# A change to a kernel

A Trainium2 kernel in Tile. Each change is traced through the code before it is run; then its result is given, and at the end why.

## The inputs

From the reference program:

~~~python
kernel_name = 'mk_gnn_resnorm_d1_gnn_r8_36cd62'
_drawn_inputs = setup_inputs
def setup_inputs(seed: int=0):
    np.random.seed(seed)
    _w = jnp.asarray
    def _rec_inputs():
        import jax
        import jax.numpy as jnp
        _gk = jax.random.key(seed)
        x = -0.000202 + 1 * jax.random.normal(jax.random.fold_in(_gk, 1), (12500, 128), jnp.float32)
        _s = jax.random.randint(jax.random.fold_in(_gk, 2), (100000,), 0, 12500, jnp.int32)
        _d = jax.random.randint(jax.random.fold_in(_gk, 3), (100000,), 0, 12500, jnp.int32)
        _loop = jnp.arange(12500, dtype=jnp.int32)
        src = jnp.concatenate([_s, _d, _loop])
        dst = jnp.concatenate([_d, _s, _loop])
        _o = jnp.argsort(dst, stable=True)
        src = src[_o]
        dst = dst[_o]
        edge_attr_128 = -4.21973e-05 + 0.999841 * jax.random.normal(jax.random.fold_in(_gk, 11), (212500, 128), jnp.float32)
        return (x, src, dst, edge_attr_128)
    x, src, dst, edge_attr_128 = _rec_inputs()
    def _L0_gnn_setup():
        import jax, jax.numpy as jnp
        import numpy as np
        NUM_HEADS = 8
        BN_EPS = 1e-05
        ATTN_EPS = 1e-06
        key = jax.random.key(seed)
        N, E, D = (6250, 75000, 128)
        ks = jax.random.split(key, 7)
        s = 1.0 / np.sqrt(D).astype(np.float32)
        return {'x': jax.random.normal(ks[0], (N, D), jnp.float32), 'edge_attr': jax.random.normal(ks[1], (E, D), jnp.float32), 'WQ': jax.random.normal(ks[2], (D, D), jnp.float32) * s, 'WK': jax.random.normal(ks[3], (D, D), jnp.float32) * s, 'WV': jax.random.normal(ks[4], (D, D), jnp.float32) * s, 'WE': jax.random.normal(ks[5], (D, D), jnp.float32) * s, 'bn_gamma': jnp.ones((D,), jnp.float32), 'bn_beta': jnp.zeros((D,), jnp.float32), 'edge_index': jax.random.randint(ks[6], (2, E), 0, N, dtype=jnp.int32)}
    _L0_gnn_all = _L0_gnn_setup()
    _L0_gnn_in = {k: v for k, v in _L0_gnn_all.items() if k in ('WQ', 'WK', 'WV', 'WE', 'bn_gamma', 'bn_beta')}
    del _L0_gnn_all
    return {'x': x, 'src': src, 'dst': dst, 'edge_attr_128': edge_attr_128, 'L0_gnn_WQ': _L0_gnn_in['WQ'], 'L0_gnn_WK': _L0_gnn_in['WK'], 'L0_gnn_WV': _L0_gnn_in['WV'], 'L0_gnn_WE': _L0_gnn_in['WE'], 'L0_gnn_bn_gamma': _L0_gnn_in['bn_gamma'], 'L0_gnn_bn_beta': _L0_gnn_in['bn_beta']}
def setup_inputs(seed=0):
    import zlib
    import numpy as np
    out = dict(_drawn_inputs(seed))
    spreads = {'L0_gnn_bn_gamma': (1.0, 0.2), 'L0_gnn_bn_beta': (0.0, 0.1)}
    factors = {}
    for name, (base, spread) in spreads.items():
        noise = np.random.default_rng([zlib.crc32(name.encode()), seed]).standard_normal(out[name].shape)
        drawn = base * np.exp(spread * noise) if base else spread * noise
        out[name] = jnp.asarray(drawn.astype(out[name].dtype))
    for name, factor in factors.items():
        out[name] = (out[name] * factor).astype(out[name].dtype)
    return out
~~~

## The kernel

This version passes the check below.

~~~python
from contextlib import ExitStack
import concourse.bass as bass
import concourse.tile as tile
from concourse import mybir
from concourse.bass import ds
from concourse._compat import with_exitstack
F32 = mybir.dt.float32
BF16 = mybir.dt.bfloat16
I32 = mybir.dt.int32
AF = mybir.ActivationFunctionType
OP = mybir.AluOpType
AX = mybir.AxisListType
ET = mybir.EngineType
P = 128
H = 8
DH = 16
W = P + H
G = 8
U = 4
WN = 64
CH = 512
NSLOT = 8
NX = 8
EARLY = 4
RUN = 64
ROWS = 8
FIRST_ROW = 5
ROW_LAG = 3
LAST = [3, 2]
def plan(N, T):
    n, r = divmod(T - sum(LAST), U)
    sizes = [U] * n + [r] * (r > 0) + list(LAST)
    assert n > 1 and len(sizes) % 2 == 0
    starts = [sum(sizes[:g]) for g in range(len(sizes))]
    cuts = list(range(0, N - 64, CH)) + [N - 64, N]
    due = {}
    thr = [0.0] * len(sizes)
    for j, c in enumerate(cuts[1:]):
        need = (c + (64 if c < N - CH else 24)) * T
        g = next((g for g, t in enumerate(starts) if t * N >= need), None)
        if g is not None:
            due.setdefault(g, []).append(j)
            thr[g] = float(c)
    return sizes, starts, cuts, due, thr
def row_groups(sizes):
    span = P // ROWS + ROW_LAG
    return [2 * g for g in range(max(FIRST_ROW + span, NX), sizes.count(U) // 2, P // ROWS)]
@with_exitstack
def gnn_kernel(
    ctx: ExitStack,
    tc: tile.TileContext,
    x: bass.AP,
    xT: bass.AP,
    src: bass.AP,
    rsrc: bass.AP,
    dst: bass.AP,
    dstb: bass.AP,
    eaT: bass.AP,
    wq: bass.AP,
    wk: bass.AP,
    wv: bass.AP,
    we: bass.AP,
    gamma: bass.AP,
    beta: bass.AP,
    thr: bass.AP,
    out: bass.AP,
    slow_only: bool = False,
):
    nc = tc.nc
    N, D = out.shape
    T = src.shape[1]
    NW = dstb.shape[1]
    usizes, ustarts, cuts, due, _ = plan(N, T)
    NG = NW // 2
    sizes = [usizes[2 * g] + usizes[2 * g + 1] for g in range(NG)]
    starts = [ustarts[2 * g] for g in range(NG)]
    NCH = len(cuts) - 1
    assert D == P and NW == len(usizes)
    ctx.enter_context(tc.manual_schedule())
    consts = ctx.enter_context(tc.tile_pool(name="consts", bufs=1))
    dram = ctx.enter_context(tc.tile_pool(name="dram", bufs=1, space=bass.MemoryType.DRAM))
    rows = ctx.enter_context(tc.tile_pool(name="rows", bufs=1))
    lps = ExitStack()
    wp = lps.enter_context(tc.tile_pool(name="work", bufs=2))
    psp = lps.enter_context(tc.tile_pool(name="psum", bufs=1, space=bass.MemoryType.PSUM))
    kvd = dram.tile([N, 2 * P], F32, name="kvd")
    relT = dram.tile([T, P], BF16, name="relT")
    small_ps = psp.tile([P, 4, P], F32, name="ps_m", bufs=1)
    sum_ps = psp.tile([P, 4 * P], F32, name="ps_a", bufs=1)
    iota_ps = sum_ps[:, W:W + P]
    def exp_ps(g):
        c = W + P + (g % 2) * G * H
        return sum_ps[:, c:c + G * H].rearrange("p (t h) -> p t h", h=H)
    nxg = min(NX, sum(k == G for k in sizes))
    srcs = consts.tile([P, T], I32, name="srcs")
    nc.scalar.dma_start(srcs[:, :nxg * G], src[:, :nxg * G])
    w_kv = consts.tile([P, 2 * P], F32, name="w_kv")
    nc.sync.dma_start(w_kv[:, :P], wk)
    nc.sync.dma_start(w_kv[:, P:], wv)
    hx = consts.tile([P, N + P], F32, name="hx")
    cut = RUN * U
    loaded = [0]
    def load_xT(upto):
        while loaded[0] < min(upto, N):
            c = loaded[0]
            n = min(512 if c < 1024 else 1024, N - c)
            nc.sync.dma_start(hx[:, c:c + n], xT[:, c:c + n])
            loaded[0] += n
    load_xT(1024)
    base_i = consts.tile([P, NW], I32, name="base_i")
    rel_i = consts.tile([P, T], I32, name="rel_i")
    rel = rel_i.bitcast(F32)
    w_q = consts.tile([P, P], F32, name="w_q")
    w_e = consts.tile([P, P], F32, name="w_e")
    gb = consts.tile([P, 2], F32, name="gb")
    def load_rest():
        nc.scalar.dma_start(base_i, bass.AP(tensor=dstb.tensor, offset=dstb.offset, ap=[[0, P], [1, NW]]))
        nc.scalar.dma_start(rel_i[:, :cut], dst[:, :cut])
        nc.scalar.dma_start(row_ids, rsrc)
        nc.scalar.dma_start(w_q, wq)
        nc.scalar.dma_start(w_e, we)
        nc.scalar.dma_start(srcs[:, nxg * G:cut], src[:, nxg * G:cut])
    def load_last():
        nc.scalar.dma_start(rel_i[:, cut:], dst[:, cut:])
        nc.scalar.dma_start(srcs[:, cut:], src[:, cut:])
        nc.scalar.dma_start(gb[:, 0:1], gamma)
        nc.scalar.dma_start(gb[:, 1:2], beta)
    io_i = wp.tile([P, 4, P], I32, name="xt", bufs=2)[:, 0, :]
    nc.gpsimd.iota(io_i, pattern=[[1, P]], base=0, channel_multiplier=0)
    pi_i = consts.tile([P, 1], I32, name="pi_i")
    nc.gpsimd.iota(pi_i, pattern=[[0, 1]], base=0, channel_multiplier=1)
    iota = consts.tile([P, P], F32, name="iota")
    nc.vector.tensor_copy(iota, io_i)
    nc.vector.tensor_copy(iota_ps, io_i)
    piota = consts.tile([P, 1], F32, name="piota")
    nc.vector.tensor_copy(piota, pi_i)
    ident = consts.tile([P, P], F32, name="ident")
    nc.vector.tensor_scalar(ident, iota, piota, None, op0=OP.is_equal)
    wiota = consts.tile([P, 1], F32, name="wiota")
    nc.vector.tensor_copy(wiota[:WN], piota[:WN])
    nc.vector.tensor_scalar(wiota[WN:], piota[WN:], float(-WN), None, op0=OP.add)
    cent = consts.tile([P, P], F32, name="cent")
    nc.vector.tensor_scalar(cent, ident, -1.0 / P, None, op0=OP.add)
    ones = consts.tile([P, 1], F32, name="ones")
    nc.vector.memset(ones, 1.0)
    ones_row = consts.tile([1, P], F32, name="ones_row")
    nc.vector.memset(ones_row, 1.0)
    eps = consts.tile([P, 1], F32, name="eps")
    nc.vector.memset(eps, 1e-5)
    nc.vector.memset(hx[:, N:], 0.0)
    stats = consts.tile([P, NCH, 6], F32, name="stats")
    KV, XG, SLOT, PAIR = {}, {}, {}, {}
    free = list(range(NSLOT))
    pending = list(range(nxg, NG))
    table = [False]
    steady = [False]
    def slot(i):
        return rows.tile([P, 2 * G * P], F32, name=f"slot{i}")
    def kv_view(g, t):
        SLOT[g] = t[0]
        v = t[1].rearrange("p (g d) -> p g d", d=2 * P)
        KV[g] = lambda a, b, c, n=P: (v[:, a:b, c:c + n] if g not in by_row or b < G else
                                      by_row[g][:, :, c:c + n])
    def gather(out, table, e):
        return nc.gpsimd.indirect_dma_start(out=out, out_offset=None, in_=table,
                                            in_offset=bass.IndirectOffsetOnAxis(ap=srcs[:, e:e + 1], axis=0))
    queued = []
    def pace(step):
        if queued:
            f, *a = queued.pop(0)
            tc.add_manual_dep(f(*a).ins, step.ins.name,
                              mybir.DependencyInfo(mybir.DependencyClass.Sync, mybir.DependencyReason.DATA),
                              reason="pace")
    by_row = {w // 2: None for w in row_groups(usizes)}
    fill = {}
    for k, g in enumerate(by_row):
        for i in range(P // ROWS):
            fill[g - ROW_LAG - P // ROWS + i] = (g, k, i)
    row_ids = consts.tile([P // ROWS, len(by_row) * ROWS], I32, name="row_ids")
    def parts(g, a, b):
        return [(a, b - 1), (b - 1, b)] if g in by_row and b == G else [(a, b)]
    def fetch_rows(g, k, i):
        if i == 0:
            by_row[g] = rows.tile([P, 1, 2 * P], F32, name="byrow", bufs=2)
        _, ids = nc.values_load_multi_w_load_instructions(
            row_ids[i:i + 1, k * ROWS:(k + 1) * ROWS], engines=(ET.SP,), min_val=0, max_val=N - 1,
            skip_runtime_bounds_check_because="node ids")
        for p, r in enumerate(ids, i * ROWS):
            nc.sync.dma_start(by_row[g][p:p + 1, 0, :], kvd[ds(r, 1), :])
    def load_kv():
        while free and pending and table[0]:
            g = pending.pop(0)
            i = free.pop(0)
            kv_view(g, (i, slot(i)))
            for j in range(sizes[g] - (g in by_row)):
                queued.append((gather, KV[g](j, j + 1, 0, 2 * P).rearrange("p a d -> p (a d)"), kvd,
                               starts[g] + j))
            while len(queued) > (G - 1 if steady[0] else 0):
                f, *a = queued.pop(0)
                f(*a)
    for g in range(nxg):
        if g % 2 == 0:
            PAIR[g // 2] = free.pop(0)
            t = slot(PAIR[g // 2])
        XG[g] = t[:, (g % 2) * G * P:(g % 2 + 1) * G * P].rearrange("p (g d) -> p g d", d=P)
        for j in range(G):
            queued.append((gather, XG[g][:, j, :], x, g * G + j))
    for _ in range(11):
        f, *a = queued.pop(0)
        f(*a)
    turn = [0]
    def evac(o, i, act=None):
        turn[0] += 1
        if act or (act is None and turn[0] % 2):
            return nc.scalar.activation(o, i, AF.Copy)
        return nc.vector.tensor_copy(o, i)
    def wide():
        t = psp.tile([P, 4, P], F32, name=("ps_e", "ps_q")[turn[0] % 2], bufs=2)
        return t.rearrange("p (a b) d -> p a (b d)", b=2)
    def turned():
        return psp.tile([P, 4, P], F32, name="ps_t", bufs=2)
    XT = {}
    def turn_x(g, a, act=None):
        XT[g, a] = wp.tile([P, 4, P], F32, name="xt", bufs=2)
        ps = turned()
        for j in range(4):
            nc.tensor.transpose(ps[:, j, :], XG[g][:, a + j, :], ident)
        evac(XT[g, a], ps, act)
    def project(g, a, ps_kv, act=None):
        for c in (0, 2):
            ps = ps_kv()
            for j in (0, 1):
                nc.tensor.matmul(ps[:, j, :], XT[g, a][:, c + j, :], w_kv, start=True, stop=True)
            evac(KV[g](a + c, a + c + 2, 0, 2 * P), ps, act)
        if a and (g % 2 or g == nxg - 1):
            free.append(PAIR[g // 2])
            load_kv()
    def within(f, g):
        if 0 <= g < NG:
            f(g)
    runs = []
    for w, k in enumerate(usizes):
        if runs and runs[-1][2] == k and runs[-1][1] - runs[-1][0] < RUN:
            runs[-1][1] = w + 1
        else:
            runs.append([w, w + 1, k])
    def vw(a, r):
        return a[:, ustarts[r[0]]:ustarts[r[0]] + (r[1] - r[0]) * r[2]].rearrange("p (g k) -> p g k", k=r[2])
    def bc(a, r):
        return a[:, r[0]:r[1], None].to_broadcast([P, r[1] - r[0], r[2]])
    base_f = consts.tile([P, NW], F32, name="base_f")
    lim = consts.tile([P, NW], F32, name="lim")
    keep = consts.tile([P, NG], F32, name="keep")
    carry = consts.tile([P, NG], F32, name="carry")
    def locate():
        nc.vector.tensor_copy(base_f, base_i)
        nc.vector.tensor_sub(lim[:, :NW - 1], base_f[:, 1:], base_f[:, :NW - 1])
        nc.vector.memset(lim[:, NW - 1:], float(P))
        of = lim.rearrange("p (g h) -> p g h", h=2)
        for h in (0, 1):
            r = slice(h * WN, (h + 1) * WN)
            nc.vector.tensor_scalar(keep[r], of[r, :, h], wiota[r], None, op0=OP.is_gt)
            nc.vector.tensor_scalar(carry[r], of[r, :, h], wiota[r], None, op0=OP.is_equal)
        nc.vector.tensor_scalar(lim, lim, WN - 0.5, None, op0=OP.min)
    def place(r):
        nc.vector.tensor_copy(vw(rel, r), vw(rel_i, r))
        nc.vector.tensor_tensor(vw(rel, r), vw(rel, r), bc(base_f, r), op=OP.subtract)
        end = ustarts[r[0]] + (r[1] - r[0]) * r[2]
        for t in range(ustarts[r[0]], end, P):
            n = min(P, end - t)
            ps = small_ps[:, 3, :]
            nc.tensor.transpose(ps[:n], rel[:, t:t + n], ident)
            row = wp.tile([P, P], BF16, name="relrow", bufs=2)
            nc.vector.tensor_copy(row[:n], ps[:n])
            nc.scalar.dma_start(relT[t:t + n, :], row[:n])
    RB = {}
    def load_rel(g):
        RB[g] = wp.tile([P, U * P], BF16, name="rb", bufs=3)
        for h in (0, 1):
            t, n = ustarts[2 * g + h], usizes[2 * g + h]
            nc.sync.dma_start(RB[g][h * WN:(h + 1) * WN, :n * P],
                              bass.AP(tensor=relT.tensor, offset=relT.offset + t * P, ap=[[0, WN], [1, n * P]]))
    mv = consts.tile([P, 2], F32, name="mv")
    ab = consts.tile([P, 2], F32, name="ab")
    def norm_factors():
        nc.vector.bn_aggr(mv, stats)
        nc.scalar.activation(ab[:, 0:1], mv[:, 1:2], AF.Sqrt, bias=eps)
        nc.vector.reciprocal(ab[:, 0:1], ab[:, 0:1])
        nc.vector.tensor_mul(ab[:, 0:1], ab[:, 0:1], gb[:, 0:1])
        nc.vector.tensor_mul(ab[:, 1:2], ab[:, 0:1], mv[:, 0:1])
        nc.vector.tensor_sub(ab[:, 1:2], gb[:, 1:2], ab[:, 1:2])
    warm = consts.tile([P, 1], F32, name="warm")
    bad = consts.tile([P, len(runs) + 1], F32, name="bad")
    bad_i = consts.tile([1, 1], I32, name="bad_i")
    def check(i):
        if i < len(runs):
            tmp = wp.tile([P, 4, P], F32, name="xt", bufs=2).rearrange("p a b -> p (a b)")[:, :RUN * U] \
                .rearrange("p (g k) -> p g k", k=U)
            r = runs[i]
            v = tmp[:, :r[1] - r[0], :r[2]]
            nc.vector.tensor_tensor(v, vw(rel, r), bc(lim, r), op=OP.is_gt)
            nc.vector.scalar_tensor_tensor(v, vw(rel, r), 0.0, v, op0=OP.is_lt, op1=OP.add,
                                           accum_out=bad[:, i:i + 1])
        elif i == len(runs):
            t, thr_s = (wp.tile([P, 4, P], F32, name="xt", bufs=2).rearrange("p a b -> p (a b)")[0:1, :NW]
                        for _ in range(2))
            assert NW <= 4 * P
            nc.sync.dma_start(thr_s, thr)
            nc.vector.memset(bad[:, i:], 0.0)
            nc.vector.tensor_tensor(t, base_f[0:1, :], thr_s, op=OP.is_lt)
            nc.vector.tensor_reduce(bad[0:1, i:], t, axis=AX.X, op=OP.add)
        elif i == len(runs) + 1:
            t = wp.tile([P, 1], F32, name="bad1", bufs=1)
            nc.vector.tensor_reduce(t, bad, axis=AX.X, op=OP.add)
            if slow_only:
                nc.vector.memset(t, 1.0)
            ps = small_ps[:, 3, :]
            nc.tensor.matmul(ps[0:1, 0:1], t, ones, start=True, stop=True)
            nc.vector.tensor_copy(bad_i, ps[0:1, 0:1])
    B4 = 4 * P
    NY = -(-N // B4)
    XR = {}
    todo = list(range(NY))
    def width(i):
        return min(B4, N - i * B4)
    def load_x():
        t = slot(free.pop(0))
        for k in range(4):
            if todo:
                i = todo.pop(0)
                XR[i] = t[:, k * B4:(k + 1) * B4]
                nc.sync.dma_start(XR[i][:, :width(i)], xT[:, i * B4:i * B4 + width(i)])
    EA, OH, OT, Q3, XW, BASE, MSG, QE, OS, AT, AGG, WT, PW = ({} for _ in range(13))
    def nt(g):
        return sizes[g]
    def halves(g):
        return [(0, usizes[2 * g]), (usizes[2 * g], nt(g))]
    def load(g):
        n = nt(g)
        EA[g] = wp.tile([P, G, P], F32, name="ea", bufs=3)
        nc.sync.dma_start(EA[g][:, :n, :].rearrange("p a b -> p (a b)"),
                          eaT[:, starts[g] * P:(starts[g] + n) * P])
    def project_main(g):
        half = [rows.tile([P, 4, 2 * P], F32, name="t", bufs=4) for _ in range(2)]
        KV[g] = lambda a, b, c, n=P: half[a // 4][:, a % 4:a % 4 + b - a, c:c + n]
        turn_x(g, 0, True)
        turn_x(g, 4, True)
        yield
        for a in (0, 4):
            project(g, a, lambda: turned().rearrange("p (a b) d -> p a (b d)", b=2), True)
            yield
    def q_window(g):
        _, BASE[g] = nc.values_load_multi_w_load_instructions(
            base_i[0:1, 2 * g:2 * g + 2], engines=(ET.Activation,), min_val=0, max_val=N,
            skip_runtime_bounds_check_because="node ids")
        XW[g] = wp.tile([P, P], F32, name="xw", bufs=7)
        for h in (0, 1):
            nc.scalar.activation(XW[g][:, h * WN:(h + 1) * WN], hx[:, ds(BASE[g][h], WN)], AF.Copy)
    def onehot(g):
        n, m = usizes[2 * g], usizes[2 * g + 1]
        t = wp.tile([P, U * P + U * WN], F32, name="oh", bufs=2)
        one = t[:, :n * P].rearrange("p (a b) -> p a b", b=P)
        two = t[:, U * P:U * P + m * WN].rearrange("p (a b) -> p a b", b=WN)
        OH[g] = [one[:, j, :] for j in range(n)] + [two[:, j, :] for j in range(m)]
        r = rel[:, starts[g]:starts[g] + nt(g)]
        nc.vector.tensor_tensor(one, iota_ps[:, None, :].to_broadcast([P, n, P]),
                                r[:, :n, None].to_broadcast([P, n, P]), op=OP.is_equal)
        nc.vector.tensor_scalar(one[:, :, WN], r[:, :n], lim[:, 2 * g:2 * g + 1], None, op0=OP.is_equal)
        pace(nc.vector.tensor_tensor(two, iota_ps[:, None, :WN].to_broadcast([P, m, WN]),
                                     r[:, n:, None].to_broadcast([P, m, WN]), op=OP.is_equal))
    def turned_onehot(g):
        OT[g] = wp.tile([P, U * P], BF16, name="ot", bufs=2)
        if usizes[2 * g] == usizes[2 * g + 1] == U:
            nc.vector.tensor_scalar(OT[g], RB[g], wiota, None, op0=OP.is_equal)
        else:
            for h in (0, 1):
                r, m = slice(h * WN, (h + 1) * WN), usizes[2 * g + h] * P
                nc.vector.tensor_scalar(OT[g][r, :m], RB[g][r, :m], wiota[r], None, op0=OP.is_equal)
    PQ, QR = {}, {}
    def q_mm(g):
        PQ[g] = small_ps[:, g % 2, :]
        nc.tensor.matmul(PQ[g], XW[g], w_q, start=True, stop=True)
    def q_hi(g):
        Q3[g] = wp.tile([P, 3, P], BF16, name="q3", bufs=2)
        nc.scalar.activation(Q3[g][:, 0, :], PQ[g], AF.Copy, scale=0.25)
    def q_mid(g):
        QR[g] = wp.tile([P, P], F32, name="qr", bufs=1)
        nc.vector.scalar_tensor_tensor(QR[g], PQ[g], 0.25, Q3[g][:, 0, :], op0=OP.mult, op1=OP.subtract)
        nc.scalar.activation(Q3[g][:, 1, :], QR[g], AF.Copy)
    def q_lo(g):
        nc.vector.tensor_sub(Q3[g][:, 2, :], QR[g], Q3[g][:, 1, :])
    def ehqe(g):
        QE[g], WT[g] = [], []
        for h, (a, b) in enumerate(halves(g)):
            eh = psp.tile([P, U * P], F32, name="ps_e", bufs=2)[:, :(b - a) * P]
            qe = psp.tile([P, U * P], F32, name="ps_q", bufs=2)[:, :(b - a) * P]
            nc.tensor.matmul(eh, w_e, EA[g][:, a:b, :].rearrange("p a b -> p (a b)"), start=True, stop=True)
            r = slice(h * WN, (h + 1) * WN)
            for k in range(3):
                nc.tensor.matmul(qe, Q3[g][r, k, :], OT[g][r, :(b - a) * P], start=(k == 0), stop=(k == 2))
            QE[g].append(qe)
            t = wp.tile([P, U * P], F32, name="wt", bufs=2)
            nc.scalar.activation(t[:, :(b - a) * P], eh, AF.Copy)
            WT[g].append(t)
    def both(g, h):
        a, b = halves(g)[h]
        t = WT[g][h][:, :(b - a) * P]
        pace(nc.vector.tensor_tensor(t, t, QE[g][h], op=OP.mult))
    def turn_back(g):
        PW[g] = []
        for h, (a, b) in enumerate(halves(g)):
            ps = turned()
            for j in range(b - a):
                nc.tensor.transpose(ps[:, j, :], WT[g][h][:, j * P:(j + 1) * P], ident)
            PW[g].append(ps)
    PR, SS, RZ = {}, {}, {}
    def products(g):
        PR[g] = wp.tile([P, G, P], F32, name="p", bufs=1)
        for i, (a, b) in enumerate(halves(g)):
            for c, d in parts(g, a, b):
                step = nc.vector.tensor_tensor(PR[g][:, c:d, :], KV[g](c, d, 0), PW[g][i][:, c - a:d - a, :],
                                               op=OP.mult)
            pace(step)
    def scores(g):
        n = nt(g)
        SS[g] = wp.tile([P, G, H], F32, name="s", bufs=1)
        pace(nc.vector.tensor_reduce(SS[g][:, :n, :], PR[g][:, :n, :].rearrange("p t (h d) -> p t h d", d=DH),
                                     axis=AX.X, op=OP.add))
    def clip_exp(g):
        n = nt(g)
        nc.vector.tensor_scalar(SS[g][:, :n, :], SS[g][:, :n, :], 5.0, -5.0, op0=OP.min, op1=OP.max)
        MSG[g] = wp.tile([P, G, W], F32, name="msg", bufs=2)
        nc.scalar.activation(exp_ps(g)[:, :n, :], SS[g][:, :n, :], AF.Exp)
        nc.scalar.activation(MSG[g][:, :n, P:], SS[g][:, :n, :], AF.Exp)
    def message(g):
        for a, b in (halves(g) if g < nxg and g not in SLOT else parts(g, 0, sizes[g])):
            nc.vector.tensor_tensor(
                MSG[g][:, a:b, :P].rearrange("p t (h d) -> p t h d", d=DH),
                KV[g](a, b, P).rearrange("p t (h d) -> p t h d", d=DH),
                exp_ps(g)[:, a:b, :, None].to_broadcast([P, b - a, H, DH]), op=OP.mult)
        if g in SLOT:
            free.append(SLOT[g])
            load_kv()
    def gather_sum(g):
        AGG[g] = sum_ps[:, :W]
        n = usizes[2 * g]
        for j in [*range(n - 1), *range(n, nt(g)), n - 1]:
            if g and j == n - 1:
                nc.tensor.matmul(AGG[g][0:1, :], carry[WN:, g - 1:g], OS[g - 1][WN:], start=False, stop=False)
            nc.tensor.matmul(AGG[g][WN if j >= n else 0:], OH[g][j], MSG[g][:, j, :], start=(j == 0),
                             stop=(j == n - 1))
    def sums_out(g):
        OS[g] = wp.tile([P, W], F32, name="os", bufs=2)
        nc.scalar.activation(OS[g], AGG[g], AF.Copy)
    def denom(g):
        RZ[g] = wp.tile([P, H], F32, name="rz", bufs=2)
        nc.vector.tensor_scalar(RZ[g], OS[g][:, P:], 1e-6, None, op0=OP.add)
    def recip(g):
        nc.vector.reciprocal(RZ[g], RZ[g])
    def attn(g):
        AT[g] = wp.tile([P, P], F32, name="at", bufs=1)
        pace(nc.vector.scalar_tensor_tensor(
            AT[g].rearrange("p (h d) -> p h d", d=DH), OS[g][:, :P].rearrange("p (h d) -> p h d", d=DH),
            keep[:, g:g + 1], RZ[g][:, :, None].to_broadcast([P, H, DH]), op0=OP.mult, op1=OP.mult))
    def add_x(g):
        ps = small_ps[:, 2, :]
        nc.tensor.matmul(ps, AT[g], ident, start=True, stop=False)
        nc.tensor.matmul(ps, ident, XW[g], start=False, stop=True)
        for h in (0, 1):
            nc.scalar.activation(hx[:, ds(BASE[g][h], WN)], ps[:, h * WN:(h + 1) * WN], AF.Copy)
    def bn_part(j):
        nc.vector.bn_stats(stats[:, j, :], hx[:, cuts[j]:cuts[j + 1]])
    NB = -(-N // P)
    def table_rows(b):
        t = rows.tile([P, 4, 2 * P], F32, name="t", bufs=4)
        for q in range(b, min(b + 4, NB), 2):
            ps = wide()
            m = min(2, NB - q)
            for i in range(m):
                n = min(P, N - (q + i) * P)
                nc.tensor.matmul(ps[:n, i, :], hx[:, (q + i) * P:(q + i) * P + n], w_kv, start=True, stop=True)
            fl = min(m, N // P - q)
            if fl:
                step = evac(t[:, q - b:q - b + fl, :], ps[:, :fl, :])
            if fl < m:
                nc.vector.tensor_copy(t[:n, q - b + fl, :], ps[:n, fl, :])
        full = min(4, N // P - b)
        if full > 0:
            nc.sync.dma_start(kvd[b * P:(b + full) * P, :].rearrange("(c p) d -> p c d", p=P), t[:, :full, :])
        if b + 4 > N // P and N % P:
            r0 = N // P * P
            nc.sync.dma_start(kvd[r0:N, :], t[:N - r0, N // P - b, :])
        while len(queued) > max(0, nxg * G - 11 - 11 * (b // 4 + 1) // 5):
            pace(step)
    NQ = -(-NB // 4)
    early = min(EARLY, nxg)
    piece = {}
    for k in range(2 * early):
        piece.setdefault(3 + k * (NQ - 4) // (2 * early), []).append((k // 2, 4 * (k % 2)))
    def both_halves(g):
        both(g, 0)
        both(g, 1)
    steps = [[(locate,)], [(place, runs[0])], [(q_window, 0), (q_window, 1)], [(q_mm, 0), (q_hi, 0)],
             [(q_mid, 0), (load_rel, 0)], [(q_lo, 0), (load, 0)], [(q_mm, 1), (q_hi, 1), (load_rel, 1)],
             [(q_mid, 1), (q_window, 2)], [(q_lo, 1), (load_rel, 2)], [(load, 1)], [(turned_onehot, 0)],
             [(turned_onehot, 1)], [], [(ehqe, 0), (both_halves, 0)], [(turn_back, 0), (q_mm, 2), (q_hi, 2)],
             [(q_mid, 2)]]
    first_step = NQ - len(steps) - 1
    assert first_step > 3 and max(piece) < first_step + 14
    for q in range(NQ):
        load_xT((q + 5) * 4 * P)
        if q == 2:
            load_rest()
        for g, a in piece.get(q, []):
            if a == 0:
                i = free.pop(0)
                kv_view(g, (i, slot(i)))
            turn_x(g, a)
        table_rows(4 * q)
        for g, a in piece.get(q, []):
            project(g, a, wide)
        k = q - first_step
        if 0 <= k < len(steps):
            for f, *a in steps[k]:
                f(*a)
    while queued:
        f, *a = queued.pop(0)
        f(*a)
    table[0] = True
    load_kv()
    ehqe(1)
    within(load, 2)
    turned_onehot(2)
    load_rel(3)
    q_window(3)
    load_rel(4)
    load(3)
    done = set()
    first_check, every = NG // 8, max(1, NG // (2 * len(runs) + 4))
    assert first_check + every * (len(runs) + 1) < NG
    steady[0] = True
    def update(g):
        denom(g)
        recip(g)
        attn(g)
        add_x(g)
    for g in range(NG):
        within(load, g + 4)
        within(load_rel, g + 5)
        if g in fill:
            fetch_rows(*fill[g])
        within(products, g)
        within(both_halves, g + 1)
        within(gather_sum, g - 1)
        within(q_mm, g + 3)
        within(scores, g)
        within(clip_exp, g)
        within(sums_out, g - 1)
        within(q_hi, g + 3)
        within(q_lo, g + 2)
        within(denom, g - 2)
        within(recip, g - 2)
        within(attn, g - 2)
        if g + 1 < nxg and g + 1 not in SLOT:
            for _ in project_main(g + 1):
                pass
        within(turn_back, g + 1)
        within(add_x, g - 2)
        within(q_window, g + 4)
        within(turned_onehot, g + 3)
        within(onehot, g)
        within(ehqe, g + 2)
        if g == NG - 1:
            update(g - 1)
            nc.scalar.activation(warm, eps, AF.Sqrt)
        within(message, g)
        within(q_mid, g + 3)
        if g == 2:
            load_last()
        for r in runs[1:]:
            if g == max(4, r[0] // 2 - 12):
                place(r)
        if g >= first_check and (g - first_check) % every == 0:
            check((g - first_check) // every)
        while free and todo and not pending:
            load_x()
        if g == NG - 2:
            flag = [nc.values_load(bad_i[0:1, 0:1], min_val=0, max_val=1 << 20,
                                   skip_runtime_bounds_check_because="a count")]
        for w in (2 * g - 3, 2 * g - 2) + (2 * g - 1, 2 * g) * (g == NG - 1):
            for j in due.get(w, []):
                bn_part(j)
                done.add(j)
    gather_sum(NG - 1)
    sums_out(NG - 1)
    update(NG - 1)
    for j in range(NCH):
        if j not in done:
            bn_part(j)
    norm_factors()
    lps.close()
    pairs = [[i] for i in range(min(2, NY))] + [list(range(i, min(i + 2, NY))) for i in range(2, NY - 1, 2)]
    if pairs[-1][-1] < NY - 1:
        pairs.append([NY - 1])
    if len(pairs[-1]) > 1 and width(NY - 1) < B4:
        pairs[-1:] = [[NY - 2], [NY - 1]]
    on_vector = {i for i in range(2, NY, 2) if width(i) == B4}
    by_reduce = {i for i in range(3, NY, 2) if width(i) == B4 and i % 6 != 1}
    def blocks(i):
        n = width(i)
        return [(k, min(P, n - k * P)) for k in range(-(-n // P))]
    def last_stage(fin, fps):
        Y, PY, V = {}, {}, {}
        row_ps = fps.tile([P, 4, P], F32, name="ps_y", bufs=8)[0:1, 0, :]
        nc.tensor.matmul(row_ps, ab[:, 1:2], cent, start=True, stop=True)
        row = fin.tile([1, P], F32, name="row", bufs=1)
        def residual(i):
            c, n = i * B4, width(i)
            Y[i] = fin.tile([P, B4], F32, name="y", bufs=6)
            y, h = Y[i][:, :n], hx[:, c:c + n]
            if i == 0:
                for a in range(0, n, 2 * P):
                    b = min(n, a + 2 * P)
                    nc.scalar.activation(y[:, a:b], h[:, a:b], AF.Identity, scale=ab[:, 0:1], bias=ab[:, 1:2])
                    nc.vector.tensor_tensor(y[:, a:b], y[:, a:b], XR[i][:, a:b], op=OP.add)
                nc.vector.tensor_copy(row, row_ps)
            elif i in on_vector:
                nc.vector.scalar_tensor_tensor(y, h, ab[:, 0:1], XR[i][:, :n], op0=OP.mult, op1=OP.add)
            else:
                nc.gpsimd.tensor_scalar(y, h, ab[:, 0:1], ab[:, 1:2], op0=OP.mult, op1=OP.add)
                nc.gpsimd.tensor_tensor(y, y, XR[i][:, :n], op=OP.add)
        def centred(i):
            PY[i] = fps.tile([P, 4, P], F32, name="ps_y", bufs=8)
            whole = i in on_vector
            if whole:
                nc.tensor.matmul(PY[i], ones_row, row[:, None, :].to_broadcast([1, 4, P]), start=True, stop=False)
            for k, m in blocks(i):
                nc.tensor.matmul(PY[i][:m, k, :], Y[i][:, k * P:k * P + m], cent, start=not whole,
                                 stop=(k == 3 or not whole))
        def spread(p):
            nb = len(blocks(p[-1]))
            return V[p[0]][:, :len(p), :nb, 0]
        def variance(p):
            v = fin.tile([P, 2, 4, 1], F32, name="v", bufs=4)
            V[p[0]] = v
            if blocks(p[-1])[-1][1] < P:
                nc.vector.memset(v, 1.0)
            for h, i in sorted(enumerate(p), key=lambda e: e[1] not in by_reduce):
                if i in by_reduce:
                    sq4 = fin.tile([P, 4, P], F32, name="sq4", bufs=2)
                    nc.scalar.activation(sq4, PY[i], AF.Square, scale=P ** -0.5)
                    nc.vector.tensor_reduce(v[:, h, :, 0], sq4, axis=AX.X, op=OP.add)
                else:
                    sq = fin.tile([P, P], F32, name="sq")
                    for k, m in blocks(i):
                        nc.scalar.activation(sq[:m], PY[i][:m, k, :], AF.Square, scale=P ** -0.5,
                                             accum_out=v[:m, h, k, :])
            nc.scalar.activation(spread(p), spread(p), AF.Sqrt, bias=eps)
        def scaled(p):
            v = V[p[0]]
            nc.vector.reciprocal(spread(p), spread(p))
            o = fin.tile([P, 2, 4, P], F32, name="o")
            for h, i in enumerate(p):
                bl = blocks(i)
                c, fb = i * B4, sum(m == P for _, m in bl)
                if fb:
                    nc.vector.tensor_tensor(o[:, h, :fb, :], PY[i][:, :fb, :],
                                            v[:, h, :fb, :].to_broadcast([P, fb, P]), op=OP.mult)
                    nc.sync.dma_start(out[c:c + fb * P, :].rearrange("(c p) d -> p c d", p=P), o[:, h, :fb, :])
                for k, m in bl[fb:]:
                    nc.vector.tensor_scalar(o[:m, h, k, :], PY[i][:m, k, :], v[:m, h, k, :], None, op0=OP.mult)
                    nc.sync.dma_start(out[c + k * P:c + k * P + m, :], o[:m, h, k, :])
        for i in range(len(pairs) + 4):
            for f, k in ((residual, i), (centred, i - 1), (variance, i - 1), (scaled, i - 2)):
                if 0 <= k < len(pairs):
                    if f in (residual, centred):
                        for c in pairs[k]:
                            f(c)
                    else:
                        f(pairs[k])
    def finish():
        with tc.tile_pool(name="fin", bufs=3) as fin, \
                tc.tile_pool(name="fps", bufs=8, space=bass.MemoryType.PSUM) as fps:
            last_stage(fin, fps)
    finish()
    with tc.If(flag[0] != 0):
        any_order(tc, N, T, hx, xT, src, dst, eaT, w_q, w_e, kvd, dram, ident, stats, cuts)
        norm_factors()
        finish()
def any_order(tc, N, T, hx, xT, src, dst, eaT, w_q, w_e, kvd, dram, ident, stats, cuts):
    nc = tc.nc
    NB = -(-N // P)
    qd = dram.tile([NB * P + P, P], F32, name="qd")
    acc = dram.tile([NB * P + P, W], F32, name="acc")
    with tc.tile_pool(name="ao", bufs=1) as ap, \
            tc.tile_pool(name="ao_ps", bufs=1, space=bass.MemoryType.PSUM) as pp:
        nc.sync.dma_start(hx[:, :N], xT)
        zero = ap.tile([P, W], F32, name="zero")
        nc.vector.memset(zero, 0.0)
        for b in range(NB + 1):
            nc.sync.dma_start(acc[b * P:(b + 1) * P, :], zero)
            qs = ap.tile([P, P], F32, name="qs", bufs=2)
            if b < NB:
                n = min(P, N + P - b * P)
                ps = pp.tile([P, P], F32, name="ps_q", bufs=2)
                nc.tensor.matmul(ps[:n], hx[:, b * P:b * P + n], w_q, start=True, stop=True)
                nc.vector.tensor_copy(qs[:n], ps[:n])
            else:
                nc.vector.memset(qs, 0.0)
            nc.sync.dma_start(qd[b * P:(b + 1) * P, :], qs)
        si = ap.tile([P, 1], I32, name="si")
        di = ap.tile([P, 1], I32, name="di")
        df = ap.tile([P, 1], F32, name="df")
        ea = ap.tile([P, P], F32, name="ea1")
        kv = ap.tile([P, 2 * P], F32, name="kv1")
        qe = ap.tile([P, P], F32, name="qe1")
        ac = ap.tile([P, W], F32, name="ac1")
        sel = ap.tile([P, P], F32, name="sel")
        s = ap.tile([P, H], F32, name="s1")
        msg = ap.tile([P, W], F32, name="msg1")
        with tc.For_i(0, T) as t:
            nc.sync.dma_start(si, src[:, ds(t, 1)])
            nc.sync.dma_start(di, dst[:, ds(t, 1)])
            nc.sync.dma_start(ea, eaT[:, ds(t * P, P)])
            nc.gpsimd.indirect_dma_start(out=kv, out_offset=None, in_=kvd,
                                         in_offset=bass.IndirectOffsetOnAxis(ap=si[:, :1], axis=0))
            nc.gpsimd.indirect_dma_start(out=qe, out_offset=None, in_=qd,
                                         in_offset=bass.IndirectOffsetOnAxis(ap=di[:, :1], axis=0))
            nc.gpsimd.indirect_dma_start(out=ac, out_offset=None, in_=acc,
                                         in_offset=bass.IndirectOffsetOnAxis(ap=di[:, :1], axis=0))
            nc.vector.tensor_copy(df, di)
            dt = pp.tile([P, P], F32, name="ps_d")
            nc.tensor.transpose(dt, df.to_broadcast([P, P]), ident)
            nc.vector.tensor_scalar(sel, dt, df, None, op0=OP.is_equal)
            eh = pp.tile([P, P], F32, name="ps_e1")
            nc.tensor.matmul(eh, ea, w_e, start=True, stop=True)
            nc.vector.scalar_tensor_tensor(qe, qe, 0.25, kv[:, :P], op0=OP.mult, op1=OP.mult)
            nc.vector.tensor_tensor(qe, qe, eh, op=OP.mult)
            nc.vector.tensor_reduce(s, qe.rearrange("p (h d) -> p h d", d=DH), axis=AX.X, op=OP.add)
            nc.vector.tensor_scalar(s, s, 5.0, -5.0, op0=OP.min, op1=OP.max)
            nc.scalar.activation(msg[:, P:], s, AF.Exp)
            nc.vector.tensor_tensor(
                msg[:, :P].rearrange("p (h d) -> p h d", d=DH), kv[:, P:].rearrange("p (h d) -> p h d", d=DH),
                msg[:, P:, None].to_broadcast([P, H, DH]), op=OP.mult)
            sm = pp.tile([P, W], F32, name="ps_s")
            nc.tensor.matmul(sm, sel, msg, start=True, stop=True)
            nc.vector.tensor_add(ac, ac, sm)
            nc.gpsimd.indirect_dma_start(out=acc, out_offset=bass.IndirectOffsetOnAxis(ap=di[:, :1], axis=0),
                                         in_=ac, in_offset=None)
        for b in range(NB):
            n = min(P, N - b * P)
            a = ap.tile([P, W], F32, name="a", bufs=2)
            nc.sync.dma_start(a, acc[b * P:(b + 1) * P, :])
            r = ap.tile([P, H], F32, name="r", bufs=2)
            nc.vector.tensor_scalar(r, a[:, P:], 1e-6, None, op0=OP.add)
            nc.vector.reciprocal(r, r)
            at = ap.tile([P, P], F32, name="at1", bufs=2)
            nc.vector.tensor_tensor(
                at.rearrange("p (h d) -> p h d", d=DH), a[:, :P].rearrange("p (h d) -> p h d", d=DH),
                r[:, :, None].to_broadcast([P, H, DH]), op=OP.mult)
            ps = pp.tile([P, P], F32, name="ps_q", bufs=2)
            nc.tensor.transpose(ps, at, ident)
            nc.vector.tensor_add(hx[:, b * P:b * P + n], hx[:, b * P:b * P + n], ps[:, :n])
        for j in range(len(cuts) - 1):
            nc.vector.bn_stats(stats[:, j, :], hx[:, cuts[j]:cuts[j + 1]])
def lay_out(x, src, dst, edge_attr_128, L0_gnn_WQ, L0_gnn_WK, L0_gnn_WV, L0_gnn_WE, L0_gnn_bn_gamma,
            L0_gnn_bn_beta):
    import numpy as np
    x, src, dst, ea = (np.asarray(a) for a in (x, src, dst, edge_attr_128))
    N, E = x.shape[0], src.shape[0]
    T = -(-E // P)
    sizes, starts, _, _, thr = plan(N, T)
    def tiles(a, fill):
        p = np.full((T * P,), fill, np.int32)
        p[:E] = a
        return np.ascontiguousarray(p.reshape(T, P).T)
    sp = tiles(src, 0)
    rsrc = [sp[:, starts[g] + G - 1].reshape(P // ROWS, ROWS) for g in row_groups(sizes)]
    eaT = np.zeros((P, T * P), np.float32)
    eaT[:, :E] = ea.T
    return {
        "x": np.ascontiguousarray(x),
        "xT": np.ascontiguousarray(x.T),
        "src": sp,
        "rsrc": np.ascontiguousarray(np.concatenate(rsrc, axis=1)),
        "dst": tiles(dst, N),
        "dstb": np.ascontiguousarray(dst[None, [t * P for t in starts]]),
        "eaT": eaT,
        "wq": np.asarray(L0_gnn_WQ), "wk": np.asarray(L0_gnn_WK),
        "wv": np.asarray(L0_gnn_WV), "we": np.asarray(L0_gnn_WE),
        "gamma": np.asarray(L0_gnn_bn_gamma).reshape(P, 1),
        "beta": np.asarray(L0_gnn_bn_beta).reshape(P, 1),
        "thr": np.asarray([thr], np.float32),
    }
def kernel(**inputs):
    import numpy as np
    import concourse.bacc as bacc
    from concourse.bass_utils import run_bass_kernel_spmd
    N = np.asarray(inputs["x"]).shape[0]
    arrays = lay_out(**inputs)
    nc = bacc.Bacc("TRN2", target_bir_lowering=False, num_devices=1)
    args = [nc.dram_tensor(k, a.shape, mybir.dt.from_np(a.dtype), kind="ExternalInput").ap()
            for k, a in arrays.items()]
    args.append(nc.dram_tensor("out", (N, P), F32, kind="ExternalOutput").ap())
    with tile.TileContext(nc) as tc:
        gnn_kernel(tc, *args)
    r = run_bass_kernel_spmd(nc, [arrays], core_ids=[0])
    return r.results[0]["out"]
~~~

## The check

Each version is built for the chip and then run in the instruction-level simulator with its race detector on. The run must end, and the outputs must be finite and agree with the reference within bounds. A version can fail by a data race, a semaphore race, a deadlock, NaN or inf, wrong values, a read of memory that it has not written, or a refusal by the build. The simulator fills memory that was never written with NaN and refuses most reads of bytes that still belong to an earlier tile. Tile gives a tile its slot at its first write; tiles of one tag take their slots in the order in which the code first writes them, while other ready work may be reordered; a deadlock over slots is found when the kernel is built. The race detector takes semaphore waits and drains, with what follows from them, as order. Queue order serves between TensorE's matmuls and transposes, except in the row-tile case below; on another engine it does not order a compute instruction's write after an earlier compute instruction's read, whatever the distance. It also counts as data races, when nothing orders them, two engines on one PSUM bank and 32-partition quadrant, reads included; two matmuls from different row tiles of one tiling mode into one bank and quadrant; and two Pool instructions in which different Q7 cores both read or both write the same 16 partitions, the cores being counted from each operand's start partition. A wait on an engine's compute instruction covers its earlier compute instructions. Most reads of SBUF or PSUM bytes last written under another tensor's name are refused, padding included.

## Change 1, to the kernel above

~~~diff
--- before.py
+++ after.py
@@ -87,10 +87,10 @@
     relT = dram.tile([T, P], BF16, name="relT")
     small_ps = psp.tile([P, 4, P], F32, name="ps_m", bufs=1)
     sum_ps = psp.tile([P, 4 * P], F32, name="ps_a", bufs=1)
-    iota_ps = sum_ps[:, W:W + P]
+    iota_ps, spare_ps = small_ps[:, 2, :], sum_ps[:, W:W + P]
     def exp_ps(g):
-        c = W + P + (g % 2) * G * H
-        return sum_ps[:, c:c + G * H].rearrange("p (t h) -> p t h", h=H)
+        c = (g % 2) * G * H
+        return small_ps[:, 3, c:c + G * H].rearrange("p (t h) -> p t h", h=H)
     nxg = min(NX, sum(k == G for k in sizes))
     srcs = consts.tile([P, T], I32, name="srcs")
     nc.scalar.dma_start(srcs[:, :nxg * G], src[:, :nxg * G])
@@ -129,13 +129,11 @@
     nc.gpsimd.iota(io_i, pattern=[[1, P]], base=0, channel_multiplier=0)
     pi_i = consts.tile([P, 1], I32, name="pi_i")
     nc.gpsimd.iota(pi_i, pattern=[[0, 1]], base=0, channel_multiplier=1)
-    iota = consts.tile([P, P], F32, name="iota")
-    nc.vector.tensor_copy(iota, io_i)
     nc.vector.tensor_copy(iota_ps, io_i)
     piota = consts.tile([P, 1], F32, name="piota")
     nc.vector.tensor_copy(piota, pi_i)
     ident = consts.tile([P, P], F32, name="ident")
-    nc.vector.tensor_scalar(ident, iota, piota, None, op0=OP.is_equal)
+    nc.vector.tensor_scalar(ident, iota_ps, piota, None, op0=OP.is_equal)
     wiota = consts.tile([P, 1], F32, name="wiota")
     nc.vector.tensor_copy(wiota[:WN], piota[:WN])
     nc.vector.tensor_scalar(wiota[WN:], piota[WN:], float(-WN), None, op0=OP.add)
@@ -268,7 +266,7 @@
         end = ustarts[r[0]] + (r[1] - r[0]) * r[2]
         for t in range(ustarts[r[0]], end, P):
             n = min(P, end - t)
-            ps = small_ps[:, 3, :]
+            ps = spare_ps
             nc.tensor.transpose(ps[:n], rel[:, t:t + n], ident)
             row = wp.tile([P, P], BF16, name="relrow", bufs=2)
             nc.vector.tensor_copy(row[:n], ps[:n])
@@ -314,7 +312,7 @@
             nc.vector.tensor_reduce(t, bad, axis=AX.X, op=OP.add)
             if slow_only:
                 nc.vector.memset(t, 1.0)
-            ps = small_ps[:, 3, :]
+            ps = spare_ps
             nc.tensor.matmul(ps[0:1, 0:1], t, ones, start=True, stop=True)
             nc.vector.tensor_copy(bad_i, ps[0:1, 0:1])
     B4 = 4 * P
@@ -353,7 +351,7 @@
         _, BASE[g] = nc.values_load_multi_w_load_instructions(
             base_i[0:1, 2 * g:2 * g + 2], engines=(ET.Activation,), min_val=0, max_val=N,
             skip_runtime_bounds_check_because="node ids")
-        XW[g] = wp.tile([P, P], F32, name="xw", bufs=7)
+        XW[g] = wp.tile([P, P], F32, name="xw", bufs=8)
         for h in (0, 1):
             nc.scalar.activation(XW[g][:, h * WN:(h + 1) * WN], hx[:, ds(BASE[g][h], WN)], AF.Copy)
     def onehot(g):
@@ -378,7 +376,7 @@
                 nc.vector.tensor_scalar(OT[g][r, :m], RB[g][r, :m], wiota[r], None, op0=OP.is_equal)
     PQ, QR = {}, {}
     def q_mm(g):
-        PQ[g] = small_ps[:, g % 2, :]
+        PQ[g] = small_ps[:, 0, :]
         nc.tensor.matmul(PQ[g], XW[g], w_q, start=True, stop=True)
     def q_hi(g):
         Q3[g] = wp.tile([P, 3, P], BF16, name="q3", bufs=2)
@@ -391,17 +389,17 @@
         nc.vector.tensor_sub(Q3[g][:, 2, :], QR[g], Q3[g][:, 1, :])
     def ehqe(g):
         QE[g], WT[g] = [], []
-        for h, (a, b) in enumerate(halves(g)):
+        for a, b in halves(g):
             eh = psp.tile([P, U * P], F32, name="ps_e", bufs=2)[:, :(b - a) * P]
-            qe = psp.tile([P, U * P], F32, name="ps_q", bufs=2)[:, :(b - a) * P]
             nc.tensor.matmul(eh, w_e, EA[g][:, a:b, :].rearrange("p a b -> p (a b)"), start=True, stop=True)
-            r = slice(h * WN, (h + 1) * WN)
-            for k in range(3):
-                nc.tensor.matmul(qe, Q3[g][r, k, :], OT[g][r, :(b - a) * P], start=(k == 0), stop=(k == 2))
-            QE[g].append(qe)
             t = wp.tile([P, U * P], F32, name="wt", bufs=2)
             nc.scalar.activation(t[:, :(b - a) * P], eh, AF.Copy)
             WT[g].append(t)
+            QE[g].append(psp.tile([P, U * P], F32, name="ps_q", bufs=2)[:, :(b - a) * P])
+        for k in range(3):
+            for h, (a, b) in enumerate(halves(g)):
+                r = slice(h * WN, (h + 1) * WN)
+                nc.tensor.matmul(QE[g][h], Q3[g][r, k, :], OT[g][r, :(b - a) * P], start=(k == 0), stop=(k == 2))
     def both(g, h):
         a, b = halves(g)[h]
         t = WT[g][h][:, :(b - a) * P]
@@ -463,9 +461,11 @@
             AT[g].rearrange("p (h d) -> p h d", d=DH), OS[g][:, :P].rearrange("p (h d) -> p h d", d=DH),
             keep[:, g:g + 1], RZ[g][:, :, None].to_broadcast([P, H, DH]), op0=OP.mult, op1=OP.mult))
     def add_x(g):
-        ps = small_ps[:, 2, :]
+        ps = small_ps[:, 1, :]
         nc.tensor.matmul(ps, AT[g], ident, start=True, stop=False)
         nc.tensor.matmul(ps, ident, XW[g], start=False, stop=True)
+    def x_out(g):
+        ps = small_ps[:, 1, :]
         for h in (0, 1):
             nc.scalar.activation(hx[:, ds(BASE[g][h], WN)], ps[:, h * WN:(h + 1) * WN], AF.Copy)
     def bn_part(j):
@@ -529,6 +529,7 @@
     table[0] = True
     load_kv()
     ehqe(1)
+    onehot(0)
     within(load, 2)
     turned_onehot(2)
     load_rel(3)
@@ -544,6 +545,7 @@
         recip(g)
         attn(g)
         add_x(g)
+        x_out(g)
     for g in range(NG):
         within(load, g + 4)
         within(load_rel, g + 5)
@@ -551,30 +553,33 @@
             fetch_rows(*fill[g])
         within(products, g)
         within(both_halves, g + 1)
+        within(add_x, g - 3)
+        within(q_mm, g + 3)
         within(gather_sum, g - 1)
-        within(q_mm, g + 3)
+        within(turn_back, g + 1)
         within(scores, g)
         within(clip_exp, g)
+        within(q_hi, g + 3)
+        within(x_out, g - 3)
         within(sums_out, g - 1)
-        within(q_hi, g + 3)
         within(q_lo, g + 2)
         within(denom, g - 2)
         within(recip, g - 2)
         within(attn, g - 2)
+        within(q_window, g + 4)
+        within(turned_onehot, g + 3)
+        within(ehqe, g + 2)
+        within(q_mid, g + 3)
+        within(onehot, g + 1)
+        if g == NG - 1:
+            add_x(g - 2)
+            x_out(g - 2)
+            update(g - 1)
+            nc.scalar.activation(warm, eps, AF.Sqrt)
+        within(message, g)
         if g + 1 < nxg and g + 1 not in SLOT:
             for _ in project_main(g + 1):
                 pass
-        within(turn_back, g + 1)
-        within(add_x, g - 2)
-        within(q_window, g + 4)
-        within(turned_onehot, g + 3)
-        within(onehot, g)
-        within(ehqe, g + 2)
-        if g == NG - 1:
-            update(g - 1)
-            nc.scalar.activation(warm, eps, AF.Sqrt)
-        within(message, g)
-        within(q_mid, g + 3)
         if g == 2:
             load_last()
         for r in runs[1:]:
@@ -587,7 +592,7 @@
         if g == NG - 2:
             flag = [nc.values_load(bad_i[0:1, 0:1], min_val=0, max_val=1 << 20,
                                    skip_runtime_bounds_check_because="a count")]
-        for w in (2 * g - 3, 2 * g - 2) + (2 * g - 1, 2 * g) * (g == NG - 1):
+        for w in range(2 * g - 5, 2 * g + 1 if g == NG - 1 else 2 * g - 3):
             for j in due.get(w, []):
                 bn_part(j)
                 done.add(j)
~~~

### Trace

1. Hunks in order.
- Views: `iota_ps` moves to `small_ps[:, 2, :]` (bank `ps_m`). `spare_ps` takes columns 136..263 of `sum_ps` (bank `ps_a`). `exp_ps` moves to `small_ps[:, 3, ...]`.
- Constants: SBUF `iota` is removed; `ident` is built from `iota_ps`.
- `place` and `check`: their PSUM scratch becomes `spare_ps`.
- `xw`: 7 to 8 slots.
- `q_mm`: always `small_ps[:, 0, :]`.
- `ehqe`: both `eh` matmuls and copies come first, then the `qe` matmuls interleaved over `h`; tags `ps_e`, `ps_q`, `wt`.
- `add_x`: moves to `small_ps[:, 1, :]`; its copies into `hx` become `x_out`.
- Prologue: `onehot(0)` added; `update` calls `x_out`.
- Main loop: reordered. `add_x`/`x_out` lag 3, `onehot` leads by 1, `turn_back(g + 1)` moves up, `project_main(g + 1)` moves below `message`; tags `ps_t`, `t`, `xt`, `oh`, `at`.
- `bn_part` windows shift by two.

2. Sizes. E = 212500 gives T = 1661. 1661 − 5 = 414 × 4, so there are 416 windows and NG = 208. `nxg` = min(8, 207) = 8 and `early` = 4. PSUM holds `ps_m` 1, `ps_a` 1, `ps_e` 2, `ps_q` 2 and `ps_t` 2 banks, 8 in all, unchanged. SBUF gains 512 B per partition for `xw` and loses 512 B for `iota`: no net growth.

3. New views. In `ps_m`, columns 0..127 hold `PQ`, 128..255 the `add_x` sum, 256..383 the iota, and 384..511 `exp_ps` (c = 0 or 64, width G·H = 64). The four ranges are disjoint. `nc.vector.tensor_copy(iota_ps, io_i)` writes the iota under `ps_m` before `tensor_scalar(ident, iota_ps, piota, ...)` reads it. That instruction has one PSUM tensor input and an SBUF pointer scalar, which is legal. Can a later `start=True` matmul in the bank erase the iota? The Trainium skill, PSUM — Partial Sum Buffer, states that such a matmul clears the written-bits and not the data, so the iota survives.

4. Accumulation groups. `add_x(g - 3)` issues its `start=True` matmul and its `start=False` matmul back to back; the `start=True` of `q_mm(g + 3)` follows both. Matmuls run in program order, so the sum is complete before the bits are cleared. In `ps_a`, the transposes of `place` and the matmul of `check` stand after `gather_sum(g - 1)` has issued its whole group, and the next group opens with `start=(j == 0)`. By that order no open group is cut; `AGG` is columns 0..135 and `spare_ps` begins at 136, so the finished sum is not overwritten.

5. Single `PQ` slot. Prologue order: `q_mm 0`, `q_hi 0`, `q_mid 0`, then `q_mm 1`, `q_hi 1`, `q_mid 1`, then the same for 2. In trip g, `q_mm(g + 3)`, `q_hi(g + 3)` and `q_mid(g + 3)` all fall inside the trip, before `q_mm(g + 4)`. Each reader precedes the next writer in the code, and Tile tracks this as a write after read on `small_ps`.

6. `ehqe`. `Q3[g][r, k, :]` starts at partition 0 for h = 0 and at 64 for h = 1: two row tiles. `QE[g][0]` and `QE[g][1]` are separate live `ps_q` tiles, hence separate banks, so interleaving over `h` puts no two row tiles into one bank. `wt` has 2 slots; `ehqe(g + 2)` needs those of `WT[g + 1]`, last read by `turn_back(g + 1)` earlier in the trip. The `ps_q` slots are freed by `both_halves(g + 1)`, also earlier.

7. Tag `ps_t`: `psp.tile([P, 4, P], F32, name="ps_t", bufs=2)`. `turn_back(g)` calls `turned()` once per half and keeps both in `PW[g]`. Their only reader is `products(g)`: `tensor_tensor(PR[g][:, c:d, :], KV[g](c, d, 0), PW[g][i][...])`. From `turn_back(g + 1)` in trip g to `products(g + 1)` in trip g + 1, both slots are held. Does anything in that span ask for `ps_t`?

8. Which trips run `project_main`? The condition is `g + 1 < nxg and g + 1 not in SLOT`. `piece` calls `kv_view` for groups 0..3 only, and `pending` starts at 8. So the call is skipped for g = 0, 1, 2 and runs for g = 3..6, groups 4..7.
- Trips 0..2: `products(g)` frees `PW[g]`, `turn_back(g + 1)` takes both slots, and nothing else uses the tag.
- Trip 3: `products(3)` frees both slots. `turn_back(4)` writes `PW[4][0]` and `PW[4][1]`. After `message(3)`, `project_main(4)` runs `turn_x(4, 0, True)`, whose `ps = turned()` is a third `ps_t` tile.

9. The cycle. Tiles of one tag are first written in code order, so `PW[4][0]` and `PW[4][1]` get their slots before the tile of `turn_x(4, 0)`. That tile needs one of them released, which needs `products(4)`. `products(4)` reads `KV[4]`, the `half` tiles of tag `t`, written only by `evac(KV[g](a + c, a + c + 2, 0, 2 * P), ps, act)` in `project(4, ...)`. `project` reads `XT[4, a]`, which comes from the blocked `turn_x`, and itself takes `turned()` tiles. In the old order `project_main(g + 1)` stood above `turn_back(g + 1)`: its six `ps_t` tiles rotated through the slots freed by `products(g)` before `PW[g + 1]` took them. The move reverses that, and no reordering of ready work frees a slot. The wait is circular, first at g = 3 and again at g = 4, 5, 6.

10. Remaining tags. `oh` has 2 slots: `onehot(0)` in the prologue, `onehot(1)` in trip 0, `onehot(2)` in trip 1 after `gather_sum(0)` has read `OH[0]`. `at` has 1 slot: `attn(g - 2)` follows `add_x(g - 3)`, the reader of the previous tile. At g = 207, `add_x(205)` and `x_out(205)` precede `update(206)`. At `q_window(g + 4)` the live `xw` tiles are g − 2..g + 4, seven of eight slots. None of these adds a cycle.

11. Statistics. Old trip g had written windows up to 2g − 3 and took `due` of 2g − 3 and 2g − 2. New trip g has written up to 2g − 5 and takes `range(2g - 5, 2g - 3)`, the same offset. Trip 206 takes 407 and 408; trip 207 takes 409..414 after `update(206)`. The rest falls to the `not in done` loop, so every chunk is covered once. `x_out` runs one trip later relative to `q_window`, which only widens the gap between reading `hx` and overwriting it.

12. Weighing. The PSUM re-layout, the interleaved `qe` matmuls and the shifted lags close on the lines quoted, and space does not grow. The `ps_t` cycle of step 9 holds on every schedule, and a deadlock over slots is found when the kernel is built, so it is met before any simulated race or value error could be. The forecast is a deadlock at `turn_x(4, 0)` in trip 3.

Verdict before the run: it deadlocks (chance of passing: 3 in 100).

### Result

The version deadlocked.

~~~text
DeadlockException: Deadlock detected!
Tile ps_t_1291 (needed by I-1292, InstMatmult from kernel.py::225) is waiting for a slot of tag 'ps_t' (without tag= or offset=, a tile's tag is its name) of pool 'psum' (bufs=2); all of that tag's slots are held by ps_t_1213, ps_t_1218.
Tile ea_1462 (needed by I-1463, InstDMACopy from kernel.py::339) is waiting for a slot of tag 'ea' (without tag= or offset=, a tile's tag is its name) of pool 'work' (bufs=3); all of that tag's slots are held by ea_1070, ea_1179, ea_1320.
If the tiles on a line above must be live at the same time, raise bufs= for their tag or give some of them another tag.
  line 810, in kernel: with tile.TileContext(nc) as tc:
~~~

## Trying a fix

Step 9 found it: ps_t_1291 is the tile of `turn_x(4, 0)`, and ps_t_1213 and ps_t_1218 are `PW[4]`. ea_1462 is a follow-on wait behind that block. The projection must precede `turn_back(g + 1)`; placing it directly above keeps the early turn.

~~~diff
--- before.py
+++ after.py
@@ -557,4 +557,7 @@
         within(q_mm, g + 3)
         within(gather_sum, g - 1)
+        if g + 1 < nxg and g + 1 not in SLOT:
+            for _ in project_main(g + 1):
+                pass
         within(turn_back, g + 1)
         within(scores, g)
@@ -578,7 +581,4 @@
             nc.scalar.activation(warm, eps, AF.Sqrt)
         within(message, g)
-        if g + 1 < nxg and g + 1 not in SLOT:
-            for _ in project_main(g + 1):
-                pass
         if g == 2:
             load_last()
~~~

In trips 3 to 6 the six `turned()` tiles of `project_main` now rotate through the slots that `products(g)` freed, and `turn_back(g + 1)` takes them last. Tag `t` holds two halves of `KV[g]` and two of `KV[g + 1]`, four in all. No space is added. The remaining risk is a fault in the new `ps_m` and `ps_a` layout that the build failure hid; steps 3 to 6 make that unlikely. Chance of passing: 87 in 100.

The patched version passed the check.

The run confirms that moving the block ends the deadlock and that no second fault shows in the check; the patched version was not run on a chip. It cures the fault and gives up the place of `project_main` below `message` in trips 3 to 6. "The projection must precede" holds only while it shares `ps_t` with two slots. The count of four halves in tag `t` does not fit trip 3: `KV[3]` lies in a slot of `rows`, so only the two halves of `KV[4]` are needed there, and four is the most that trips 4 to 6 hold. The other hunks passed together, none tested alone.

## Why change 1 failed

The deciding rule is how Tile gives out slots: a tile keeps its slot until its last use, and, as the description of the check says, tiles of one tag are first written in code order. Before the change, `project_main(g + 1)` stood above `turn_back(g + 1)`, so `KV[g + 1]` was complete before tiles that only `products(g + 1)` releases took both slots.

On a chip. The build stops while the instructions are being ordered, so no program exists and nothing reaches a chip.

The trace in hindsight. Steps 7 to 9 decided it, and they hold. The patched version differs from the failing one only in the place of the `project_main` block, so the PSUM re-layout, the interleaved `qe` matmuls, the single `PQ` range and the shifted lags pass the check together with that block above `turn_back(g + 1)`. The trace did not foresee the `ea` line of the message and named no second fault; none showed.

To carry over. When steps of a pipelined loop are reordered, list for each tag the span from a tile's first write to its last reader, and check that no step inside a span with all slots held asks for that tag while the last reader depends on it. Include steps that run in only a few trips.
